# A change to a kernel

A Trainium2 kernel in Tile for eight cores. Each change is traced through the code before it is run; then its result is given, and at the end why.

## The inputs

From the reference program:

~~~python
kernel_name = 'mk_flamingo_gated_d1_seqx_r4_1186a5'
~~~

The reference program's inputs, by name, type and shape, before any split over the cores:

~~~text
x: bfloat16 [32, 256, 256]
ctx_2048: bfloat16 [32, 77, 512]
g_xattn: bfloat16 [1]
g_ffn: bfloat16 [1]
L0_xattn_Wq: bfloat16 [256, 1024]
L0_xattn_Wkv: bfloat16 [512, 2048]
L0_xattn_null_kv: bfloat16 [2, 64]
L0_xattn_Wout: bfloat16 [1024, 256]
L0_xattn_ln_scale: bfloat16 [256]
L0_xattn_ln_bias: bfloat16 [256]
L0_ffn_Wr: bfloat16 [256, 32]
L0_ffn_br: bfloat16 [32]
L0_ffn_Wg_s: bfloat16 [256, 128]
L0_ffn_bg_s: bfloat16 [128]
L0_ffn_Wu_s: bfloat16 [256, 128]
L0_ffn_bu_s: bfloat16 [128]
L0_ffn_Wd_s: bfloat16 [128, 256]
L0_ffn_bd_s: bfloat16 [256]
L0_ffn_Wg: bfloat16 [32, 256, 128]
L0_ffn_bg: bfloat16 [32, 128]
L0_ffn_Wu: bfloat16 [32, 256, 128]
L0_ffn_bu: bfloat16 [32, 128]
L0_ffn_Wd: bfloat16 [32, 128, 256]
L0_ffn_bd: bfloat16 [32, 256]
~~~

## The kernel

This version passes the check below.

~~~python
import concourse.bass as bass
import concourse.tile as tile
from concourse import mybir
from concourse.kernels.custom_comms.mesh import tile_mesh_allgather_device
BF = mybir.dt.bfloat16
F32 = mybir.dt.float32
ALU = mybir.AluOpType
ACTF = mybir.ActivationFunctionType
AX = mybir.AxisListType
def input_shard_spec():
    ax = ("core_a", "core_b", "hbm")
    return {"x": (ax, None, None), "ctx_2048": (ax, None, None)}
def kernel(tc, ins, outs):
    nc = tc.nc
    ins = {k: v[tuple(slice(None) for _ in v.shape)] for k, v in ins.items()}
    out = outs[0][:, :, :]
    NB, J = 4, 78
    with (
        tc.sbuf_pool(name="per", bufs=1) as per,
        tc.sbuf_pool(name="rot", bufs=2) as rot,
        tc.psum_pool(name="ps", bufs=1) as ps,
        tc.tile_pool(name="dr", bufs=1, space=bass.MemoryType.DRAM) as dr,
    ):
        pel = [None]
        def MM(*a, **k):
            r = nc.tensor.matmul(*a, **k)
            pel[0] = r.ins
            return r
        def TR(**k):
            r = nc.tensor.transpose(**k)
            pel[0] = r.ins
            return r
        class Rec:
            def __init__(self, eng):
                self.eng, self.ins = eng, None
            def __getattr__(self, name):
                f = getattr(self.eng, name)
                def run(*a, **k):
                    r = f(*a, **k)
                    self.ins = r.ins
                    return r
                return run
        dve = Rec(nc.vector)
        NBUF = {"w": 3, "a": 2, "x": 1, "y0": 1, "y1": 1}
        rings = {"w": [0, ["w"]], "a": [0, ["a", "y0", "a", "y1", "x"]]}
        marks = set()
        def P(ring, shape, dt, name):
            r = rings[ring]
            tag = r[1][r[0] % len(r[1])]
            r[0] += 1
            return ps.tile(shape, dt, tag=tag, bufs=NBUF[tag], name=name)
        def W(shape, dt=F32, name="w"):
            return P("w", shape, dt, name)
        def A(shape, dt=F32, name="a"):
            return P("a", shape, dt, name)
        cx = per.tile([77, 4, 512], BF, tag="cx", name="cx")
        cv = ins["ctx_2048"].rearrange("b m c -> m b c")
        nc.sync.dma_start(out=cx[:, :, 0:256], in_=cv[:, :, 0:256])
        nc.sync.dma_start(out=cx[:, :, 256:512], in_=cv[:, :, 256:512])
        nkt = per.tile([128, 1], BF, name="nkt")
        nkd = ins["L0_xattn_null_kv"].rearrange("t (d o) -> t d o", o=1)
        nc.scalar.dma_start(out=nkt[0:64, :], in_=nkd[0])
        nc.scalar.dma_start(out=nkt[64:128, :], in_=nkd[0])
        xs = per.tile([128, 8, 256], BF, name="xs")
        xv = ins["x"].rearrange("b (s p) d -> p (b s) d", p=128)
        wkv = per.tile([128, 4, 2048], BF, tag="wkv", name="wkv")
        wkv_d = ins["L0_xattn_Wkv"].rearrange("(k p) f -> p k f", p=128)
        nc.sync.dma_start(out=wkv[:, :, 0:256], in_=wkv_d[:, :, 0:256])
        nc.sync.dma_start(out=xs[:, 0:2], in_=xv[:, 0:2])
        nc.sync.dma_start(out=wkv[:, :, 256:512], in_=wkv_d[:, :, 256:512])
        nc.sync.dma_start(out=wkv[:, :, 512:1024], in_=wkv_d[:, :, 512:1024])
        nc.sync.dma_start(out=xs[:, 2:8], in_=xv[:, 2:8])
        wq = per.tile([128, 2, 1024], BF, name="wq")
        nc.sync.dma_start(out=wq[:], in_=ins["L0_xattn_Wq"].rearrange("(k p) f -> p k f", p=128))
        V = per.tile([J, NB, 16, 65], BF, name="V")
        nc.gpsimd.memset(V[:, :, :, 64:65], 1.0)
        nvd = ins["L0_xattn_null_kv"][1:2, :].unsqueeze(1).to_broadcast([1, 64, 64])
        nc.sync.dma_start(out=wkv[:, :, 1024:1536], in_=wkv_d[:, :, 1024:1536])
        nc.sync.dma_start(out=wkv[:, :, 1536:2048], in_=wkv_d[:, :, 1536:2048])
        nc.sync.dma_start(out=V[77:78, :, :, 0:64].rearrange("p b h d -> p (b h) d"), in_=nvd)
        wo = per.tile([128, 8, 256], BF, name="wo")
        nc.sync.dma_start(out=wo[:], in_=ins["L0_xattn_Wout"].rearrange("(k p) f -> p k f", p=128))
        gg = per.tile([128, 2], BF, name="gg")
        nc.sync.dma_start(out=gg[:, 0:1], in_=ins["g_xattn"].unsqueeze(0).to_broadcast([128, 1]))
        nc.sync.dma_start(out=gg[:, 1:2], in_=ins["g_ffn"].unsqueeze(0).to_broadcast([128, 1]))
        lsb = per.tile([128, 2, 256], BF, name="lsb")
        nc.sync.dma_start(out=lsb[:, 0, :], in_=ins["L0_xattn_ln_scale"].unsqueeze(0).to_broadcast([128, 256]))
        nc.sync.dma_start(out=lsb[:, 1, :], in_=ins["L0_xattn_ln_bias"].unsqueeze(0).to_broadcast([128, 256]))
        brb = per.tile([128, 32], BF, name="brb")
        nc.sync.dma_start(out=brb[:], in_=ins["L0_ffn_br"].unsqueeze(0).to_broadcast([128, 32]))
        wr = per.tile([128, 2, 32], BF, name="wr")
        nc.sync.dma_start(out=wr[:], in_=ins["L0_ffn_Wr"].rearrange("(p k) e -> p k e", k=2))
        bias_n = per.tile([66, 128], BF, name="bias_n")
        nc.sync.dma_start(out=bias_n[0:32, :], in_=ins["L0_ffn_bg"])
        nc.sync.dma_start(out=bias_n[32:33, :], in_=ins["L0_ffn_bg_s"].unsqueeze(0))
        nc.sync.dma_start(out=bias_n[33:65, :], in_=ins["L0_ffn_bu"])
        nc.sync.dma_start(out=bias_n[65:66, :], in_=ins["L0_ffn_bu_s"].unsqueeze(0))
        wg = per.tile([128, 33, 2, 128], BF, name="wg")
        wu = per.tile([128, 33, 2, 128], BF, name="wu")
        wd = per.tile([128, 33, 256], BF, name="wd")
        nc.sync.dma_start(out=wg[:, 32], in_=ins["L0_ffn_Wg_s"].rearrange("(p k) i -> p k i", k=2))
        nc.sync.dma_start(out=wu[:, 32], in_=ins["L0_ffn_Wu_s"].rearrange("(p k) i -> p k i", k=2))
        nc.sync.dma_start(out=wd[:, 32], in_=ins["L0_ffn_Wd_s"])
        bda = per.tile([33, 256], BF, name="bda")
        nc.sync.dma_start(out=bda[0:32, :], in_=ins["L0_ffn_bd"])
        nc.sync.dma_start(out=bda[32:33, :], in_=ins["L0_ffn_bd_s"].unsqueeze(0))
        for s in range(0, 32, 8):
            nc.sync.dma_start(out=wg[:, s:s + 8], in_=ins["L0_ffn_Wg"][s:s + 8].rearrange("e (p k) i -> p e k i", k=2))
            nc.sync.dma_start(out=wu[:, s:s + 8], in_=ins["L0_ffn_Wu"][s:s + 8].rearrange("e (p k) i -> p e k i", k=2))
            nc.sync.dma_start(out=wd[:, s:s + 8], in_=ins["L0_ffn_Wd"][s:s + 8].rearrange("e i h -> i e h"))
        zero = per.tile([128, 512], BF, name="zero")
        dve.memset(zero[:], 0.0)
        warm = W([128, 512], name="warm")
        for _ in range(8):
            MM(warm[:], lhsT=zero[:, 0:128], rhs=zero[:], start=True, stop=True)
        ident = per.tile([128, 128], BF, name="ident")
        dve.memset(ident[:], 0.0)
        nc.gpsimd.affine_select(out=ident[:], in_=ident[:], compare_op=ALU.not_equal, fill=1.0,
                                base=0, pattern=[[-1, 128]], channel_multiplier=1)
        mhalf = per.tile([128, 2], F32, name="mhalf")
        dve.memset(mhalf[:], -0.5)
        wT = per.tile([33, 1024], BF, name="wT")
        wdram = dr.tile([32, 1024], BF, name="wdram")
        xnT = per.tile([128, 2, 1024], BF, name="xnT")
        x1 = per.tile([128, 8, 256], F32, name="x1")
        cT = per.tile([128, 4, NB * 77], BF, name="cT")
        kT = per.tile([128, 8, NB, J], BF, name="kT")
        sel = per.tile([128, 8, J], BF, name="sel")
        mwide = per.tile([128, 8, 128], BF, name="mwide")
        bgu = per.tile([128, 66], F32, name="bgu")
        bgh = per.tile([128, 33], F32, name="bgh")
        tg = per.tile([128, 2], F32, name="tg")
        ls2 = per.tile([128, 256], F32, name="ls2")
        lb2 = per.tile([128, 256], F32, name="lb2")
        dve.memset(sel[:], 0.0)
        dve.memset(mwide[:], 0.0)
        dve.memset(wT[32:33, :], 1.0)
        def const1():
            for base in (0, -64):
                nc.gpsimd.affine_select(out=sel[:], in_=sel[:], compare_op=ALU.not_equal, fill=-1.0,
                                        base=base, pattern=[[-1, 8], [0, J]], channel_multiplier=1)
        def const2():
            nc.scalar.activation(out=tg[:], in_=gg[:], func=ACTF.Tanh)
            dve.tensor_scalar(out=ls2[:], in0=lsb[:, 0, :], scalar1=tg[:, 0:1], scalar2=None, op0=ALU.mult)
            dve.tensor_scalar(out=lb2[:], in0=lsb[:, 1, :], scalar1=tg[:, 0:1], scalar2=None, op0=ALU.mult)
        def biasT():
            pb = A([128, 66], BF, name="pb")
            TR(out=pb[:], in_=bias_n[:], identity=ident[0:66, 0:66])
            dve.tensor_copy(out=bgu[:], in_=pb[:])
            dve.tensor_scalar(out=bgh[:], in0=pb[:, 0:33], scalar1=0.5, scalar2=None, op0=ALU.mult)
        pows = [None]
        def ln_stats(src, n, eps, tag):
            st = rot.tile([128, n, 6], F32, tag=tag + "st", name="st")
            mv = rot.tile([128, n, 2], F32, tag=tag + "mv", name="mv", bufs=4)
            rs = rot.tile([128, n], F32, tag=tag + "rs", name="rs", bufs=4)
            for i, s in enumerate(src):
                dve.bn_stats(out=st[:, i, :], in_=s)
                dve.bn_aggr(out=mv[:, i, :], in_=st[:, i, :])
            nc.gpsimd.tensor_scalar(out=rs[:], in0=mv[:, :, 1], scalar1=float(eps), scalar2=None, op0=ALU.add)
            pows[0] = nc.gpsimd.tensor_tensor(out=rs[:], in0=rs[:], in1=mhalf[:, 0:n], op=ALU.pow)
            return mv, rs
        def ln1_stats(b):
            with tc.issue_after(dve.ins):
                ln1_stats_(b)
        def ln1_stats_(b):
            mv, rs = ln_stats([xs[:, 2 * b + i, :] for i in range(2)], 2, 1e-5, "l1")
            xn = rot.tile([128, 2, 256], BF, tag="xn", name="xn", bufs=4)
            for i in range(2):
                dve.tensor_scalar(out=xn[:, i, :], in0=xs[:, 2 * b + i, :], scalar1=mv[:, i, 0:1],
                                        scalar2=rs[:, i:i + 1], op0=ALU.subtract, op1=ALU.mult)
            xns[b] = xn
        xns = {}
        def ln1(b):
            xn = xns[b]
            pt = W([128, 2, 256], BF, name="pt")
            with tc.issue_after(pel[0]):
                for i in range(2):
                    for k in range(2):
                        TR(out=pt[:, k, i * 128:(i + 1) * 128], in_=xn[:, i, k * 128:(k + 1) * 128],
                           identity=ident[:])
            dve.tensor_copy(out=xnT[:, :, b * 256:(b + 1) * 256], in_=pt[:])
        def ctxT():
            dve.tensor_copy(out=kT[:, :, :, 77], in_=nkt[:].unsqueeze(2).to_broadcast([128, 8, NB]))
            for kk in range(2):
                pc = W([128, 2, NB, 78], BF, name="pc")
                for k in range(2):
                    for b in range(NB):
                        c0 = (2 * kk + k) * 128
                        TR(out=pc[:, k, b, 0:77], in_=cx[:, b, c0:c0 + 128], identity=ident[0:77, 0:77])
                nc.scalar.copy(out=cT[:, 2 * kk:2 * kk + 2].rearrange("p k (b j) -> p (k b) j", j=77),
                               in_=pc[:, :, :, 0:77].rearrange("p k b j -> p (k b) j"))
        def kproj(m):
            pk = W([128, NB, 77], name="pk")
            for k in range(4):
                mm = MM(pk[:].rearrange("p b j -> p (b j)"), lhsT=wkv[:, k, m * 128:(m + 1) * 128],
                                 rhs=cT[:, k], start=k == 0, stop=k == 3)
            nc.scalar.copy(out=kT[:, m, :, 0:77], in_=pk[:])
            return mm
        def vproj0(hh):
            pv = W([77, 512], name="pv")
            for k in range(4):
                MM(pv[:], lhsT=cT[:, k, 0:77], rhs=wkv[:, k, 1024 + hh * 512:1024 + (hh + 1) * 512],
                                 start=k == 0, stop=k == 3)
            nc.scalar.copy(out=V[0:77, 0, hh * 8:(hh + 1) * 8, 0:64], in_=pv[:].rearrange("p (h d) -> p h d", h=8))
        def vproj(c, hh):
            r0, nr = c * 128, (128, 103)[c]
            pv = W([128, 512], name="pv")
            for k in range(4):
                MM(pv[0:nr, :], lhsT=cT[:, k, 77 + r0:77 + r0 + nr],
                                 rhs=wkv[:, k, 1024 + hh * 512:1024 + (hh + 1) * 512], start=k == 0, stop=k == 3)
            vs = rot.tile([128, 512], BF, tag="vs", name="vs")
            nc.scalar.copy(out=vs[0:nr, :], in_=pv[0:nr, :])
            for b in range(1, 4):
                lo, hi = max(r0, (b - 1) * 77), min(r0 + nr, b * 77)
                if lo < hi:
                    nc.sync.dma_start(out=V[lo - (b - 1) * 77:hi - (b - 1) * 77, b, hh * 8:(hh + 1) * 8, 0:64],
                                      in_=vs[lo - r0:hi - r0, :].rearrange("p (h d) -> p h d", h=8))
        qTs = {}
        def qproj(b, j):
            if j == 0:
                qTs[b] = rot.tile([128, 8, 256], BF, tag="qT", name="qT", bufs=3)
            pq = A([128, 2, 256], name="pq")
            for i in range(2):
                m = 2 * j + i
                for k in range(2):
                    MM(pq[:, i, :], lhsT=wq[:, k, m * 128:(m + 1) * 128],
                                     rhs=xnT[:, k, b * 256:(b + 1) * 256], start=k == 0, stop=k == 1)
            nc.scalar.mul(out=qTs[b][:, 2 * j:2 * j + 2, :], in_=pq[:], mul=0.125)
        def attn(b):
            for j in range(4):
                qproj(b, j)
                yield
            qT = qTs[b]
            mT = rot.tile([128, 256], BF, tag="mT", name="mT")
            for tt in range(2):
                t = 2 * b + tt
                for q in range(2):
                    ss = [A([128, 4, J], name="s%d" % o) for o in range(2)]
                    for i in range(4):
                        p = 4 * q + i
                        for o in range(2):
                            MM(ss[o][:, i, :], lhsT=qT[64 * o:64 * o + 64, p, tt * 128:(tt + 1) * 128],
                                             rhs=kT[64 * o:64 * o + 64, p, b, :], start=True, stop=True)
                    for o in range(2):
                        dve.reduce_max(out=mwide[:, t, 64 * o + 4 * q:64 * o + 4 * q + 4], in_=ss[o][:], axis=AX.X)
                    yield
            pm = A([128, 256], BF, name="pm")
            with tc.issue_after(pel[0]):
                for tt in range(2):
                    TR(out=pm[:, tt * 128:(tt + 1) * 128], in_=mwide[:, 2 * b + tt, :], identity=ident[:])
            dve.tensor_copy(out=mT[:], in_=pm[:])
            yield
            eT = rot.tile([J, 8, 2, 256], BF, tag="eT", name="eT")
            for q in range(4):
                ss = [A([J, 512], name="sT%d" % o) for o in range(2)]
                for i in range(2):
                    p = 2 * q + i
                    for o in range(2):
                        MM(ss[o][:, i * 256:(i + 1) * 256], lhsT=kT[64 * o:64 * o + 64, p, b, :],
                                         rhs=qT[64 * o:64 * o + 64, p, :], start=True, stop=False)
                    for o in range(2):
                        MM(ss[o][:, i * 256:(i + 1) * 256], lhsT=sel[64 * o:64 * o + 64, p, :],
                                         rhs=mT[64 * o:64 * o + 64, :], start=False, stop=True)
                for o in range(2):
                    act_chain(nc.scalar.activation, out=eT[:, 2 * q:2 * q + 2, o, :],
                              in_=ss[o][:].rearrange("p (i t) -> p i t", i=2), func=ACTF.Exp)
            marks.add(b)
            yield
            obs = []
            with tc.issue_after(pows[0].ins):
                for t in (2 * b, 2 * b + 1):
                    nc.gpsimd.tensor_tensor(out=x1[:, t, :], in0=xs[:, t, :], in1=lb2[:], op=ALU.add)
            for tt in range(2):
                ob = rot.tile([128, 16, 64], BF, tag="ob", name="ob")
                obs.append(ob)
                for h0, g in ((0, 6), (6, 6), (12, 4)):
                    po = A([128, g, 65], name="po")
                    for i in range(g):
                        h = h0 + i
                        MM(po[:, i, :], lhsT=eT[:, h // 2, h % 2, tt * 128:(tt + 1) * 128],
                                         rhs=V[:, b, h, :], start=True, stop=True)
                    rr = rot.tile([128, g], F32, tag="rr%d" % g, name="rr")
                    dve.reciprocal(out=rr[:], in_=po[:, :, 64])
                    dve.tensor_tensor(out=ob[:, h0:h0 + g, :], in0=po[:, :, 0:64],
                                            in1=rr[:].unsqueeze(2).to_broadcast([128, g, 64]), op=ALU.mult)
                    yield
            oTs = []
            for tt in range(2):
                pt = A([128, 8, 128], BF, name="pt2")
                obf = obs[tt][:].rearrange("p h d -> p (h d)")
                for k in range(8):
                    TR(out=pt[:, k, :], in_=obf[:, k * 128:(k + 1) * 128], identity=ident[:])
                oT = rot.tile([128, 8, 128], BF, tag="oT", name="oT")
                nc.scalar.copy(out=oT[:], in_=pt[:])
                oTs.append(oT)
                yield
            x2 = rot.tile([128, 2, 256], BF, tag="x2", name="x2")
            for tt in range(2):
                t = 2 * b + tt
                px = A([128, 256], name="px")
                for k in range(8):
                    MM(px[:], lhsT=oTs[tt][:, k, :], rhs=wo[:, k, :], start=k == 0, stop=k == 7)
                mv, rs = ln_stats([px[:]], 1, 1e-6, "lo")
                tmp = rot.tile([128, 256], F32, tag="tmp", name="tmp")
                dve.scalar_tensor_tensor(out=tmp[:], in0=px[:], scalar=mv[:, 0, 0:1], in1=ls2[:],
                                               op0=ALU.subtract, op1=ALU.mult)
                dve.scalar_tensor_tensor(out=x1[:, t, :], in0=tmp[:], scalar=rs[:, 0:1], in1=x1[:, t, :],
                                               op0=ALU.mult, op1=ALU.add)
                yield
            mv, rs = ln_stats([x1[:, 2 * b + i, :] for i in range(2)], 2, 1e-5, "l2")
            for tt in range(2):
                t = 2 * b + tt
                dve.tensor_scalar(out=x2[:, tt, :], in0=x1[:, t, :], scalar1=mv[:, tt, 0:1], scalar2=rs[:, tt:tt + 1],
                                        op0=ALU.subtract, op1=ALU.mult)
            yield
            p2 = A([128, 2, 256], BF, name="p2")
            with tc.issue_after(pel[0]):
                for tt in range(2):
                    for k in range(2):
                        TR(out=p2[:, k, tt * 128:(tt + 1) * 128], in_=x2[:, tt, k::2], identity=ident[:])
            dve.tensor_copy(out=x2T[:, :, b * 256:(b + 1) * 256], in_=p2[:])
            yield
            pl = A([128, 2, 32], name="pl")
            with tc.issue_after(pel[0]):
                for tt in range(2):
                    t = 2 * b + tt
                    for k in range(2):
                        MM(pl[:, tt, :], lhsT=x2T[:, k, t * 128:(t + 1) * 128], rhs=wr[:, k, :],
                                         start=k == 0, stop=k == 1)
            lg = rot.tile([128, 2, 32], F32, tag="lg", name="lg")
            dve.tensor_tensor(out=lg[:], in0=pl[:], in1=brb[:].unsqueeze(1).to_broadcast([128, 2, 32]), op=ALU.add)
            af = rot.tile([128, 2, 32], F32, tag="af", name="af")
            nc.scalar.activation(out=lg[:], in_=lg[:], func=ACTF.Tanh, scale=0.5)
            dve.tensor_scalar(out=af[:], in0=lg[:], scalar1=0.5, scalar2=0.5, op0=ALU.mult, op1=ALU.add)
            m8 = rot.tile([128, 2, 8], F32, tag="m8", name="m8")
            rp = rot.tile([128, 2, 32], F32, tag="rp", name="rp")
            sm = rot.tile([128, 2], F32, tag="sm", name="sm")
            for tt in range(2):
                dve.max(out=m8[:, tt, :], in_=af[:, tt, :])
                dve.match_replace(out=rp[:, tt, :], in_to_replace=m8[:, tt, :], in_values=af[:, tt, :], imm_value=0.0)
            dve.reduce_sum(out=sm[:], in_=m8[:], axis=AX.X)
            dve.tensor_scalar(out=sm[:], in0=sm[:], scalar1=1e-9, scalar2=None, op0=ALU.add)
            dve.reciprocal(out=sm[:], in_=sm[:])
            dve.tensor_tensor(out=af[:], in0=af[:], in1=rp[:], op=ALU.subtract)
            wb = rot.tile([128, 2, 32], BF, tag="wb", name="wb")
            dve.tensor_tensor(out=wb[:], in0=af[:], in1=sm[:].unsqueeze(2).to_broadcast([128, 2, 32]), op=ALU.mult)
            yield
            pw = A([32, 256], BF, name="pw")
            with tc.issue_after(pel[0]):
                for tt in range(2):
                    TR(out=pw[:, tt * 128:(tt + 1) * 128], in_=wb[:, tt, :], identity=ident[:])
            dve.tensor_copy(out=wT[0:32, b * 256:(b + 1) * 256], in_=pw[:])
            nc.sync.dma_start(out=wdram[:, b * 256:(b + 1) * 256], in_=wT[0:32, b * 256:(b + 1) * 256])
            yield
        last_act = [None]
        tanh_form = [False]
        ffn_on = [False]
        NHEAD = 8
        def act_chain(f, **kw):
            if last_act[0] is None:
                r = f(**kw)
            else:
                with tc.issue_after(last_act[0]):
                    r = f(**kw)
            last_act[0] = r.ins
        def ffn_pair(bs):
            head = [32] + list(range(NHEAD))
            items = [(e, bs[:1]) for e in head] + [(e, bs) for e in range(NHEAD, 32)] + [(e, bs[1:]) for e in head]
            ys = {}
            pend = []
            def down(e, bl, h):
                for c, b in enumerate(bl):
                    first = b not in ys
                    if first:
                        ys[b] = ps.tile([128, 2, 256], F32, tag="y%d" % (b % 2), bufs=1, name="y")
                    for t in range(2):
                        MM(ys[b][:, t, :], lhsT=h[:, (2 * c + t) * 128:(2 * c + t + 1) * 128], rhs=wd[:, e, :],
                           start=first and t == 0, stop=False, skip_group_check=True)
            def finish(b):
                y = ys[b]
                of = rot.tile([128, 2, 256], BF, tag="of", name="of")
                for t in range(2):
                    MM(y[:, t, :], lhsT=wT[:, (2 * b + t) * 128:(2 * b + t + 1) * 128], rhs=bda[:],
                       start=False, stop=t == 1, skip_group_check=True)
                for t in range(2):
                    dve.scalar_tensor_tensor(out=of[:, t, :], in0=y[:, t, :], scalar=tg[:, 1:2],
                                             in1=x1[:, 2 * b + t, :], op0=ALU.mult, op1=ALU.add)
                ev = rot.tile([128, 8, 512], BF, tag="eT", name="ev")
                tile_mesh_allgather_device(tc, ev[:], of[:].rearrange("p t d -> p (t d)"),
                                           "R P F -> S P R F", replica_groups=[list(range(8))])
                ov = out.rearrange("(r c) (s p) d -> r p c s d", r=8, p=128)
                for r in range(8):
                    nc.sync.dma_start(out=ov[r, :, b], in_=ev[:, r].rearrange("p (t d) -> p t d", t=2))
            for n, (e, bl) in enumerate(items):
                T, t0 = 256 * len(bl), 256 * bl[0]
                if e < 32 and e % 4 == 0:
                    wbc = rot.tile([128, 4, 512], BF, tag="wbc", name="wbc", bufs=4)
                    nc.sync.dma_start(out=wbc[:, :, 0:T],
                                      in_=wdram[e:e + 4, t0:t0 + T].unsqueeze(0).to_broadcast([128, 4, T]))
                if len(bl) == 1:
                    gu = W([128, 2, 256], name="gu")
                    g, u = gu[:, 0, :], gu[:, 1, :]
                else:
                    g, u = W([128, 512], name="g")[:], W([128, 512], name="u")[:]
                for w_, p_ in ((wg, g), (wu, u)):
                    for k in range(2):
                        MM(p_, lhsT=w_[:, e, k, :], rhs=x2T[:, k, t0:t0 + T], start=k == 0, stop=k == 1)
                gb = rot.tile([128, 512], BF, tag="gb", name="gb", bufs=3)
                h1 = rot.tile([128, 512], BF, tag="h1", name="h1", bufs=4)
                tform = tanh_form[0]
                if tform:
                    th = rot.tile([128, 512], F32, tag="th", name="th", bufs=2)
                    act_chain(nc.scalar.activation, out=gb[:, 0:T], in_=g, func=ACTF.Identity, bias=bgh[:, e:e + 1], scale=0.5)
                    act_chain(nc.scalar.activation, out=th[:, 0:T], in_=g, func=ACTF.Tanh, bias=bgh[:, e:e + 1], scale=0.5)
                else:
                    act_chain(nc.scalar.activation, out=gb[:, 0:T], in_=g, func=ACTF.Silu, bias=bgu[:, e:e + 1])
                dve.scalar_tensor_tensor(out=h1[:, 0:T], in0=u, scalar=bgu[:, 33 + e:34 + e], in1=gb[:, 0:T],
                                         op0=ALU.add, op1=ALU.mult)
                h = h1
                if tform:
                    h = rot.tile([128, 512], BF, tag="h2", name="h2", bufs=2)
                    dve.scalar_tensor_tensor(out=h[:, 0:T], in0=th[:, 0:T], scalar=1.0, in1=h1[:, 0:T],
                                             op0=ALU.add, op1=ALU.mult)
                if e < 32:
                    hw = rot.tile([128, 512], BF, tag="h", name="h", bufs=5)
                    eng = nc.gpsimd if n % 2 == 0 or tform else dve
                    eng.tensor_tensor(out=hw[:, 0:T], in0=h[:, 0:T], in1=wbc[:, e % 4, 0:T], op=ALU.mult)
                    h = hw
                pend.append((e, bl, h))
                if len(pend) > 3:
                    down(*pend.pop(0))
                if n == len(items) - len(head) + 3:
                    finish(bs[0])
                yield
            for q in pend:
                down(*q)
            finish(bs[1])
            yield
        def ffn_last(b):
            t0 = b * 256
            hs = rot.tile([128, 512], BF, tag="hs", name="hs", bufs=1)
            hk = [per.tile([128, 16, 512], BF, tag="wkv", name="hk")]
            hk += [rot.tile([128, 8, 512], BF, tag="eT", name="hk") for _ in range(2)]
            ys = {}
            order = [32] + list(range(32))
            def hsel(e):
                if e == 32:
                    return hs[:]
                return hk[0][:, e, :] if e < 16 else hk[e // 8 - 1][:, e % 8, :]
            def down(e, t):
                MM(ys[t], lhsT=hsel(e)[:, t * 128:(t + 1) * 128], rhs=wd[:, e, :],
                   start=e == 32, stop=False)
            def bias(t):
                MM(ys[t], lhsT=wT[:, t0 + t * 128:t0 + (t + 1) * 128], rhs=bda[:], start=False, stop=True)
            def finish(t):
                of = rot.tile([128, 256], BF, tag="ofl", name="ofl")
                dve.scalar_tensor_tensor(out=of[:], in0=ys[t], scalar=tg[:, 1:2], in1=x1[:, 2 * b + t, :],
                                         op0=ALU.mult, op1=ALU.add)
                if t < 3:
                    ev = rot.tile([128, 8, 256], BF, tag="qT", name="evl", bufs=3)
                else:
                    ev = per.tile([128, 8, 256], BF, tag="cx", name="evl")
                tile_mesh_allgather_device(tc, ev[:], of[:], "R P F -> S P R F", replica_groups=[list(range(8))])
                ov = out.rearrange("(r c) (s p) d -> c s p r d", r=8, p=128)
                for r in range(0, 8, 2):
                    nc.sync.dma_start(out=ov[b + t // 2, t % 2, :, r:r + 2], in_=ev[:, r:r + 2])
            yl = ps.tile([128, 256], F32, tag="y0", bufs=1, name="yl")
            ys[0] = yl[:]
            pend = []
            for n, e in enumerate(order):
                if e < 32 and e % 4 == 0:
                    wbc = rot.tile([128, 4, 512], BF, tag="wbc", name="wbc", bufs=4)
                    nc.sync.dma_start(out=wbc[:], in_=wdram[e:e + 4, t0:t0 + 512].unsqueeze(0).to_broadcast([128, 4, 512]))
                g, u = W([128, 512], name="g"), W([128, 512], name="u")
                for p_, w_ in ((g, wg), (u, wu)):
                    for k in range(2):
                        MM(p_[:], lhsT=w_[:, e, k, :], rhs=x2T[:, k, t0:t0 + 512], start=k == 0, stop=k == 1)
                gb = rot.tile([128, 512], BF, tag="gb", name="gb", bufs=3)
                act_chain(nc.scalar.activation, out=gb[:], in_=g[:], func=ACTF.Silu, bias=bgu[:, e:e + 1])
                h1 = hs if e == 32 else rot.tile([128, 512], BF, tag="h1", name="h1", bufs=4)
                dve.scalar_tensor_tensor(out=h1[:], in0=u[:], scalar=bgu[:, 33 + e:34 + e], in1=gb[:],
                                         op0=ALU.add, op1=ALU.mult)
                if e < 32:
                    eng = nc.gpsimd if e % 2 == 1 and e < 30 else dve
                    eng.tensor_tensor(out=hsel(e), in0=h1[:], in1=wbc[:, e % 4, :], op=ALU.mult)
                pend.append(e)
                if len(pend) > 3:
                    e = pend.pop(0)
                    down(e, 0)
                yield
            for e in pend:
                down(e, 0)
            bias(0)
            finish(0)
            for t, tag in ((1, "y1"), (2, "x"), (3, "y0")):
                yl = ps.tile([128, 256], F32, tag=tag, bufs=1, name="yl")
                ys[t] = yl[:]
                for e in order:
                    down(e, t)
                bias(t)
                finish(t)
            yield
        def seq(*gens):
            for g in gens:
                yield from g
        def call(f, *a):
            f(*a)
            yield
        def merge(a, b, na, nb_):
            live = [a, b]
            while live:
                for g, n in ((a, na), (b, nb_)):
                    if g in live:
                        for _ in range(n):
                            if next(g, "end") == "end":
                                live.remove(g)
                                break
        def hp(g, off):
            while True:
                with tc.high_priority(off):
                    if next(g, "end") == "end":
                        return
                yield
        def zipped(a, b, na, nb_):
            while True:
                for _ in range(na):
                    if next(a, "end") == "end":
                        return
                take(b, nb_)
        def take(g, n):
            for _ in range(n):
                if next(g, "end") == "end":
                    return
        ctxT()
        kproj(0)
        kproj(1)
        ln1_stats(0)
        const1()
        for m in range(2, 8):
            kproj(m)
            if m == 5:
                ln1(0)
        for b in range(1, 4):
            ln1_stats(b)
        x2T = per.tile([128, 2, 1024], BF, tag="cx", name="x2T")
        a0, a1, a2, a3 = attn(0), attn(1), attn(2), attn(3)
        take(a0, 4)
        h0, h1 = hp(a0, 150), a1
        fill = [call(vproj0, 0), call(vproj0, 1), call(const2), call(ln1, 1), call(vproj, 0, 0), call(vproj, 0, 1)]
        for f in fill:
            take(h0, 1)
            take(f, 1)
        for _ in range(5):
            take(h0, 1)
            take(h1, 1)
        take(call(biasT), 1)
        for _ in range(4):
            take(h0, 1)
            take(h1, 1)
        take(call(vproj, 1, 0), 1)
        take(h0, 1)
        take(h1, 1)
        take(call(vproj, 1, 1), 1)
        while 1 not in marks:
            take(h1, 1)
        take(h0, 1)
        take(h1, 1)
        take(call(ln1, 2), 1)
        take(h0, 1)
        take(h1, 1)
        take(call(ln1, 3), 1)
        take(h0, 9)
        rings["a"] = [0, ["a", "y1", "a", "x"]]
        r1 = hp(h1, 150)
        f = ffn_pair([0, 1])
        n = 0
        while next(r1, "end") != "end":
            take(r1, 0)
            if n < NHEAD + 1:
                take(f, 1)
            else:
                take(a2, 1)
            n += 1
        rings["a"] = [0, ["a", "a", "x"]]
        ffn_on[0] = True
        merge(f, hp(seq(a2, a3), 150), 2, 3)
        rings["w"] = [0, ["w", "a", "w", "x", "a", "w"]]
        take(ffn_last(2), 99)
~~~

## The check

Each version is built for the chip and then run in the instruction-level simulator with its race detector on. The run must end, and the outputs must be finite and agree with the reference within bounds. A version can fail by a data race, a semaphore race, a deadlock, NaN or inf, wrong values, a read of memory that it has not written, or a refusal by the build. The simulator fills memory that was never written with NaN and refuses most reads of bytes that still belong to an earlier tile. Tile gives a tile its slot at its first write; tiles of one tag take their slots in the order in which the code first writes them, while other ready work may be reordered; a deadlock over slots is found when the kernel is built. The race detector takes semaphore waits and drains, with what follows from them, as order. Queue order serves between TensorE's matmuls and transposes, except in the row-tile case below; on another engine it does not order a compute instruction's write after an earlier compute instruction's read, whatever the distance. It also counts as data races, when nothing orders them, two engines on one PSUM bank and 32-partition quadrant, reads included; two matmuls from different row tiles of one tiling mode into one bank and quadrant; and two Pool instructions in which different Q7 cores both read or both write the same 16 partitions, the cores being counted from each operand's start partition. A wait on an engine's compute instruction covers its earlier compute instructions. Most reads of SBUF or PSUM bytes last written under another tensor's name are refused, padding included.

## Change 1, to the kernel above

~~~diff
--- before.py
+++ after.py
@@ -178,7 +178,10 @@
                     for k in range(2):
                         TR(out=pt[:, k, i * 128:(i + 1) * 128], in_=xn[:, i, k * 128:(k + 1) * 128],
                            identity=ident[:])
-            dve.tensor_copy(out=xnT[:, :, b * 256:(b + 1) * 256], in_=pt[:])
+            if b == 0:
+                dve.tensor_copy(out=xnT[:, :, 0:256], in_=pt[:])
+            else:
+                nc.scalar.copy(out=xnT[:, :, b * 256:(b + 1) * 256], in_=pt[:])
         def ctxT():
             dve.tensor_copy(out=kT[:, :, :, 77], in_=nkt[:].unsqueeze(2).to_broadcast([128, 8, NB]))
             for kk in range(2):
@@ -363,6 +366,12 @@
                 with tc.issue_after(last_act[0]):
                     r = f(**kw)
             last_act[0] = r.ins
+        wpre = {}
+        rest = []
+        def load_wbc_last(g4):
+            wbc = rot.tile([128, 4, 512], BF, tag="wbc", name="wbc", bufs=4)
+            nc.sync.dma_start(out=wbc[:], in_=wdram[4 * g4:4 * g4 + 4, 512:1024].unsqueeze(0).to_broadcast([128, 4, 512]))
+            wpre[g4] = wbc
         def ffn_pair(bs):
             head = [32] + list(range(NHEAD))
             items = [(e, bs[:1]) for e in head] + [(e, bs) for e in range(NHEAD, 32)] + [(e, bs[1:]) for e in head]
@@ -434,6 +443,10 @@
                 yield
             for q in pend:
                 down(*q)
+            while next(rest[0], "end") != "end":
+                pass
+            for g4 in range(2):
+                load_wbc_last(g4)
             finish(bs[1])
             yield
         def ffn_last(b):
@@ -469,8 +482,9 @@
             pend = []
             for n, e in enumerate(order):
                 if e < 32 and e % 4 == 0:
-                    wbc = rot.tile([128, 4, 512], BF, tag="wbc", name="wbc", bufs=4)
-                    nc.sync.dma_start(out=wbc[:], in_=wdram[e:e + 4, t0:t0 + 512].unsqueeze(0).to_broadcast([128, 4, 512]))
+                    if e // 4 not in wpre:
+                        load_wbc_last(e // 4)
+                    wbc = wpre[e // 4]
                 g, u = W([128, 512], name="g"), W([128, 512], name="u")
                 for p_, w_ in ((g, wg), (u, wu)):
                     for k in range(2):
@@ -583,6 +597,7 @@
             n += 1
         rings["a"] = [0, ["a", "a", "x"]]
         ffn_on[0] = True
-        merge(f, hp(seq(a2, a3), 150), 2, 3)
+        rest.append(hp(seq(a2, a3), 150))
+        merge(f, rest[0], 2, 3)
         rings["w"] = [0, ["w", "a", "w", "x", "a", "w"]]
         take(ffn_last(2), 99)
~~~

### Trace

1. Hunks in order.
 - `ln1`: the PSUM-to-SBUF copy of `pt` stays on `dve` for b = 0 and moves to `nc.scalar.copy` for b = 1..3. It touches the "w" ring tile and `xnT` columns `b*256:(b+1)*256`.
 - New `wpre`, `rest` and `load_wbc_last(g4)`: a "wbc" tile (`rot`, 4 slots) filled from `wdram` rows 4*g4..4*g4+3, columns 512:1024.
 - `ffn_pair` tail: drains `rest[0]`, loads groups 0 and 1, then `finish(bs[1])`.
 - `ffn_last`: takes `wbc` from `wpre`, loading it if absent.
 - Main code: `rest.append(hp(seq(a2, a3), 150))`, then `merge(f, rest[0], 2, 3)`.

2. Legality of the new copy. `pt` is `W([128, 2, 256], BF)`, 1024 bytes per partition and so inside one 2 KiB bank. The source is a PSUM bf16 read, and the destination is SBUF bf16. By the Trainium skill's PSUM page, ScalarE may read PSUM at any dtype at element alignment; the 4-byte rule concerns writes into PSUM only. A copy of bf16 through fp32 is exact. Both operands have shape [128, 2, 256]. Nothing is wrong with the operand.

3. Does the move break a handle? `ln1_stats` uses `tc.issue_after(dve.ins)`, and `dve.ins` is set by each `dve` call. `ln1(0)` runs at m == 5, before `ln1_stats(1)`; it still goes through `dve`, so that handle is unchanged. `ln1(1)`, `ln1(2)` and `ln1(3)` come after all `ln1_stats` calls, and `dve.ins` has no other reader. `last_act` is untouched, since the copy is not made through `act_chain`.

4. Who orders the new copy? The `TR` writes of `pt` precede it (RAW on PSUM, TensorE to ScalarE), and `qproj(b, j)` reads `xnT[:, k, b*256:(b+1)*256]` afterwards. Both accesses go through tiles, so Tile emits the waits. For b = 1, the reader `attn(1)` starts with `take(h1, 1)` in the five-trip loop, after `fill` has run `call(ln1, 1)`. For b = 2, `a2` is first advanced in the `r1` loop, after `call(ln1, 2)` and `call(ln1, 3)`. No `xnT` column is written twice, so no WAR arises there.
 The "w" slot of `pt` is reused by a later "w" tile, written by TensorE. That write must now wait for the ScalarE copy, which Tile's release of `pt` covers because the copy is an accessor.

5. Could the new ScalarE copy close a cycle with the `act_chain` edges? Those edges run from each new activation to the previous one in code order. The copy depends on transposes that depend on `xn` (DVE, GpSimd) and on `pel[0]`, all earlier in the code. Every edge points backward in code order, and a "w" tile's predecessor is released by earlier code. Code order therefore satisfies every constraint, and no cycle forms.

6. Does `next(rest[0])` inside `f` re-enter a running generator, or find an empty list? First, advances of `f` before `rest.append`: the `r1` loop gives `f` one step while `n < NHEAD + 1`, so at most 9 steps. Items number 9 + 24 + 9 = 42, so the tail is not reached and `rest` is filled before it. Inside `merge`, `f` runs while `rest[0]` is suspended, so a `next` on it is legal.

7. How much is left for the drain? `attn` yields 4 (qproj) + 4 (scores) + 1 + 1 + 6 + 2 + 2 + 1 + 1 + 1 + 1 = 24. `h1` takes 5 + 4 + 1, which puts 1 in `marks` at the tenth; the `while` does nothing, then 2 more follow, 12 in all. `r1` has 12 left, giving 9 steps to `f` and 3 to `a2`. So `seq(a2, a3)` has 21 + 24 = 45 yields, 15 rounds of 3.
 `f` has done 30 further items by then, and 33 remain at the start. In round 16 `f` does 2 more and `rest[0]` returns "end". In round 17 it does item 33 and is then removed or advanced: the second `next` enters the tail. The drain finds an exhausted generator, gets "end" at once, and traces nothing. The "a", "x" and "eT" tile orders are the same as before the change.

8. Are `wdram` columns 512:1024 written before the loads, in code order? `attn(2)` and `attn(3)` each end with `nc.sync.dma_start(out=wdram[:, b*256:(b+1)*256], ...)`, covering 512:768 and 768:1024 for all 32 rows. Both are traced by round 15, ahead of the tail. The Trainium skill says two DMAs on one queue are not ordered and that a completion semaphore is needed. `wdram` is a tile of a DRAM pool, so Tile tracks the RAW and supplies that wait. Had the loads been traced earlier, they would have read unwritten bytes; step 7 shows otherwise.

9. The "wbc" slots. In the pair, loads occur at e = 0, 4 (b0), then 8, 12, 16, 20, 24, 28, then 0, 4 (b1): tiles 0..9. The new tiles are 10 and 11, taking the slots of tiles 6 (e = 24) and 7 (e = 28). Those are last read by the multiplications of e = 27 and e = 31, traced before the tail.
 In `ffn_last`, e = 0 and e = 4 find keys 0 and 1; e = 8 loads tile 12 in the slot of tile 8, whose readers (the b1 head, e 0..3) are all traced. At e = 16, tile 14 replaces tile 10 after e = 3. At e = 28, tile 17 replaces tile 13 (e = 12..15). No tile needs five live slots, and no slot waits on later code.

10. Contents. `t0` in `ffn_last(2)` is 512, so the old `t0:t0 + 512` equals 512:1024, and `4 * g4` equals e at e % 4 == 0. The reader uses `wbc[:, e % 4, :]`, fully written. Space does not grow: same tag, shape and `bufs`.

11. Does placing the loads before `finish(bs[1])` stall the cores? They are on the sync queue ahead of that gather's output stores. Their data and slot waits are the `wdram` writes and the release of tiles 6 and 7, none of which reads what that gather brings. The gather's body is left out, but the loads touch none of its operands (`ev`, `of`).

12. Weighing. The riskiest new access is the early read of `wdram[..., 512:1024]` in `load_wbc_last(0)`. It is closed by `while next(rest[0], "end") != "end"` together with the count in step 7, and by Tile's tracking of the DRAM tile. The second is the ScalarE read of `pt`, an ordinary tracked access. No fault remains, so the forecast is that the version passes.

Verdict before the run: it passes the check (chance of passing: 93 in 100).

### Result

The version passed the check.

## Why change 1 passed

A near version produced NaN or inf:

~~~text
concourse.bass_interp.WorkerFailure: Worker process crashed during simulation: 1 (exit code 1), 2 (exit code 1), 3 (exit code 1), 4 (exit code 1), 5 (exit code 1), 6 (exit code 1), 7 (exit code 1), 8 (exit code 1)
Worker 1 raised bass_rust.NonfiniteError: wdram_182 has 131072 nan elements, 50%
(The other workers' errors are in this exception's `raised`, and on stderr.)
~~~

From that version to this one:

~~~diff
--- before.py
+++ after.py
@@ -368,4 +368,5 @@
             last_act[0] = r.ins
         wpre = {}
+        rest = []
         def load_wbc_last(g4):
             wbc = rot.tile([128, 4, 512], BF, tag="wbc", name="wbc", bufs=4)
@@ -440,10 +441,11 @@
                 if n == len(items) - len(head) + 3:
                     finish(bs[0])
-                if n == len(items) - 5:
-                    for g4 in range(2):
-                        load_wbc_last(g4)
                 yield
             for q in pend:
                 down(*q)
+            while next(rest[0], "end") != "end":
+                pass
+            for g4 in range(2):
+                load_wbc_last(g4)
             finish(bs[1])
             yield
@@ -596,5 +598,6 @@
         rings["a"] = [0, ["a", "a", "x"]]
         ffn_on[0] = True
-        merge(f, hp(seq(a2, a3), 150), 2, 3)
+        rest.append(hp(seq(a2, a3), 150))
+        merge(f, rest[0], 2, 3)
         rings["w"] = [0, ["w", "a", "w", "x", "a", "w"]]
         take(ffn_last(2), 99)
~~~

The risk is when `load_wbc_last` reads `wdram[..., 512:1024]`. Those columns are written by `attn(2)` (512:768) and `attn(3)` (768:1024), each just before its last yield.

Recounted from the code: `attn` has 24 yields. `a2` has done 3 when `merge(f, rest[0], 2, 3)` starts, so 45 remain. `f` has done items 0 to 8 of 42. In round 15, `f` traces items 37 and 38 after only 42 of those 45 steps.

The near version loaded at `n == len(items) - 5`, which is item 37. At that point `attn(2)` was complete, but `attn(3)` was three steps short of its `wdram` write. Each load reads 128 x 4 x 512 = 262144 elements, half of them from 768:1024; that half is the message's "131072 nan elements, 50%".

The deciding rule follows from the code and the result: a tracked read is ordered after writes traced earlier, and a write traced later cannot feed it. Here the loads sit in the tail after item 41, entered in round 17, while the last `wdram` write is traced in round 15. The `while next(rest[0], "end") != "end"` line guarantees this whatever the ratio. At 2 to 3 the generator has already ended in round 16, so the loop traces nothing and the later position alone suffices.

The trace in hindsight. The forecast was right. Step 7's recount decided it, with step 8 naming the two writers; 24 yields, 45 left, 33 items left and round 17 all recount correctly. Step 12 credits too much to the loop where it says the read "is closed by `while next(rest[0], "end") != "end"` together with the count": as step 7 itself found, that loop meets an exhausted generator and traces nothing, so the tail position closes the read and the loop only guards other ratios. Step 11 rested in part on the gather's left-out body; the pass settles that doubt for the simulator. The pass also settles the "wbc" slots of step 9 and the ScalarE copy of steps 2 to 5 there, not on a chip.

To carry over. When a load of a scratch tile is hoisted into one of two interleaved generators, count the steps of both to see whether every write of the columns it reads is traced first; the tile's tracking cannot order the read after a write that comes later in the trace.
